# A change to a kernel

A Trainium2 kernel in raw Bass. Each change is traced through the code before it is run; then its result is given, and at the end why.

## The inputs

From the reference program:

~~~python
kernel_name = 'mk_early_fusion_d1_tok_img768_r4_188ae3'
~~~

The reference program's inputs, by name, type and shape:

~~~text
x: float32 [8, 3, 112, 112]
txt: float32 [8, 128, 192]
L0_tok_W: float32 [768, 192]
L0_tok_b: float32 [192]
L0_tok_positions: float32 [1, 192, 14, 14]
L0_tok_cls_embedding: float32 [1, 1, 192]
L0_attn_e: float32 [2, 512, 192]
L0_attn_p: float32 [2, 512, 192]
L0_attn_ln_w: float32 [192]
L0_attn_W_qk: float32 [12, 192]
L0_attn_W_o: float32 [192, 2304]
L0_attn_wte: float32 [50257, 192]
L0_ffn_gate_w: float32 [192, 16]
L0_ffn_gate_b: float32 [16]
L0_ffn_bias: float32 [16]
L0_ffn_Wu: float32 [16, 192, 128]
L0_ffn_bu: float32 [16, 128]
L0_ffn_Wg: float32 [16, 192, 128]
L0_ffn_bg: float32 [16, 128]
L0_ffn_Wd: float32 [16, 128, 192]
L0_ffn_bd: float32 [16, 192]
L0_ffn_sWu: float32 [192, 128]
L0_ffn_sbu: float32 [128]
L0_ffn_sWg: float32 [192, 128]
L0_ffn_sbg: float32 [128]
L0_ffn_sWd: float32 [128, 192]
L0_ffn_sbd: float32 [192]
~~~

## The kernel

This version passes the check below. Parts that the changes do not touch are left out, as marked.

~~~python
import math
from contextlib import ExitStack
import numpy as np
import concourse.bass as bass
from concourse import mybir
F32 = mybir.dt.float32
F32R = mybir.dt.float32r
BF16 = mybir.dt.bfloat16
ALU = mybir.AluOpType
ACT = mybir.ActivationFunctionType
AX = mybir.AxisListType
P = 128
EPS = 1e-5
MASKED = -1e30
NEVER = -3e38
class Tally:
    def __init__(self, sem):
        self.sem, self.base, self.n = sem, 0, 0
    @property
    def at(self):
        return self.base + self.n
    def mark(self, ins):
        ins.then_inc(self.sem, 1)
        self.n += 1
def early_fusion_kernel(nc, x, txt, tok_W, tok_b, tok_pos, tok_cls, ln_w, W_qk, W_o, wte,
                        gate_w, gate_b, bias, experts, bdown, rows, out):
    PAIRS, _, KX, _ = x.shape
    B = 2 * PAIRS
    NTXT, _, E = txt.shape
    NPOS = 49
    NIMG = 1 + NPOS
    S = NIMG + NTXT
    TAIL = S - P
    NH = W_qk.shape[1] // 2
    EB = E - P
    V = wte.shape[0]
    NW, _, WX = experts.shape
    NE = NW - 1
    HID = P
    GRP = 4
    UPB = NH // GRP
    UPP = 2 * UPB
    SP = P + 64
    CW = 2 * S
    TT = 2 * TAIL
    COLS = [(0, P), (CW - P, P), (P, TT)]
    NCH = NH * E // P
    SCALE = float(E) ** -0.5
    WROWS = V // P
    WR = 14
    NCHUNK = WROWS // WR
    WREST = V - P * WROWS
    assert TAIL <= 64 and EB == 64 and WX == 4 * HID + E + 2 and WROWS == WR * NCHUNK and NH == GRP * UPB
    assert PAIRS == 4 and KX == 6 and NPOS <= 64
    NT = 3 * PAIRS
    TG = NE // 2
    TOPK = 4
    ROUTE = 2.5
    KEPT = 8
    WAH0 = 3
    RING = 4
    STEPS = NW
    with ExitStack() as ctx:
        def sb(name, shape, dt=F32):
            return ctx.enter_context(nc.sbuf_tensor(name, shape, dt))
        def sem(name):
            return ctx.enter_context(nc.semaphore(name))
        bank = [ctx.enter_context(nc.psum_tensor(f"bank{n}", [P, 512], F32)) for n in range(8)]
# ... lines 69 to 83 left out
        tokb = sb("tokb", [P, E])
        sizes = (("area_a", 2 * NH * SP), ("area_b", 2 * NH * SP), ("area_o", NCH * CW), ("area_w", 2 * WR * E),
                 ("area_k", KEPT * WX))
        with ExitStack() as plain:
            area_a, area_b, area_o, area_w, area_k = [plain.enter_context(nc.sbuf_tensor(n, [P, c], F32)) for n, c in sizes]
        round_a, round_b, round_o, round_w, round_k = [ctx.enter_context(nc.sbuf_tensor(n + "_r", [P, c], F32R))
                                                       for n, c in sizes]
        def part_of(area, at, *shape):
            n = 1
            for d in shape[1:]:
                n *= d
            names = "abcd"[:len(shape) - 1]
            dims = {c: d for c, d in zip(names, shape[1:])}
            return area[0:shape[0], at:at + n].rearrange(f"p ({' '.join(names)}) -> p {' '.join(names)}", **dims)
        woT = sb("woT", [P, NCH, E])
        w2 = sb("w2", [P, 2, NH])
        w2a, w2b = w2[:, 0], w2[:, 1]
        ROWS = [slice(0, 64), slice(64, P)]
        SIDE = [bank[n][:, 0:2 * P] for n in range(2)]
        SIDE_TAIL = [bank[n][:, 2 * P:2 * P + S] for n in range(2)]
# ... lines 104 to 111 left out
        R = sb("R", [P, NT, E])
# ... lines 113 to 129 left out
        pT1 = sb("pT1", [P, GRP, TAIL])
        oT = part_of(area_o, 0, P, NCH, CW)
        ximg = area_o[:, 0:PAIRS * KX * P].rearrange("p (i k t) -> p i k t", i=PAIRS, k=KX)
        wbar = sb("wbar", [P, 3, E])
        wrest = sb("wrest", [P, E])
        avg = sb("avg", [P, 2])
        cbc = sb("cbc", [P, E])
        xf = hin[:].rearrange("p b c e -> p (b c e)").rearrange("p (i t e) -> p i t e", i=PAIRS, t=3)
        lg = sb("lg", [P, 3, NE])
        mx = sb("mx", [P, 3])
        sc = sb("sc", [P, 3, NE])
        ebase = sb("ebase", [P, 3, NE])
        sel = sb("sel", [P, 3, NE])
        gs = sb("gs", [P, 3, TG])
        top8 = sb("top8", [P, 3, 8])
        above = sb("above", [P, 3, NE])
        tied = sb("tied", [P, 3, NE])
        room = sb("room", [P, 3])
        PAD = 8
        scan = sb("scan", [P, 2, 3, PAD + NE])
        wts = sb("wts", [P, NT, NW])
        emb_bank = [bank[n] for n in (6, 5, 4, 7)]
        in_a = area_a.shape[1] // WX
        def expert_at(e, plain):
            kept, a, b = (area_k, area_a, area_b) if plain else (round_k, round_a, round_b)
            region, n = (kept, e) if e < KEPT else (a, e - KEPT) if e < KEPT + in_a else (b, e - KEPT - in_a)
            return region[:, n * WX:(n + 1) * WX]
        def wx(e):
            return expert_at(e, True)
        wah_early = sb("wah_early", [P, WAH0, 2, HID], F32R)
        wah_late = part_of(round_o, 0, P, NW - WAH0, 2, HID)
        def wah(e):
            return wah_early[:, e] if e < WAH0 else wah_late[:, e - WAH0]
        def wa(e):
            return wx(e)[:, 0:2 * HID].rearrange("p (c k) -> p c k", c=2)
        def wb(e):
            return wx(e)[:, 2 * HID:4 * HID].rearrange("p (c k) -> p c k", c=2)
        def wal(e):
            return expert_at(e, False)[:, 0:2 * HID].rearrange("p (c k) -> p c k", c=2)
        def wbs(e):
            return expert_at(e, False)[:, 2 * HID:4 * HID].rearrange("p (c k) -> p c k", c=2)
        def wdn(e):
            return wx(e)[:, 4 * HID:4 * HID + E]
        def bcol(e, c):
            return wx(e)[:, 4 * HID + E + c:4 * HID + E + c + 1]
        wbt = sb("wbt", [P, 2, 2, HID], F32R)
        at = (NW - KEPT - in_a) * WX
# ... lines 177 to 201 left out
        xnT_psum = sem("xnT_psum")
        xnT_ready = sem("xnT_ready")
        qa_ready = sem("qa_ready")
        qb_ready = sem("qb_ready")
# ... lines 206 to 214 left out
        pv_done = sem("pv_done")
        ot_act = sem("ot_act")
        ot_dve = sem("ot_dve")
        wo_done = sem("wo_done")
        proj_read = sem("proj_read")
        wte_in = [sem("wte_in_even"), sem("wte_in_odd")]
# ... lines 221 to 258 left out
        def _(sp):
            TM = P - NIMG
            def text_in(n, b0, b1):
                sp.dma_start(hin[NIMG:P, b0:b1, 0, :], txt[0:TM, b0:b1, :]).then_inc(s_text[n], 16)
                sp.dma_start(hin[0:TAIL, b0:b1, 1, :], txt[TM:NTXT, b0:b1, :]).then_inc(s_text[n], 16)
# ... lines 264 to 272 left out
            for k in range(2):
                sp.dma_start(htail[TAIL * k:TAIL * k + TAIL, :, :], txt[TM:NTXT, k::2, :]).then_inc(s_text[1], 16)
            sp.dma_start(woT[:], W_o).then_inc(s_wo, 16)
            sp.dma_start(gwa[:], gate_w[0:P, :]).then_inc(s_small2, 16)
            sp.dma_start(gwb[:], gate_w[P:2 * P, :]).then_inc(s_small2, 16)
# ... lines 278 to 281 left out
            for e in range(KEPT):
                sp.dma_start(wx(e), experts[e]).then_inc(w_in[e], 16)
            sp.wait_ge(scores_of[1], UPP * PAIRS)
            for e in range(KEPT, NW):
                sp.dma_start(wx(e), experts[e]).then_inc(w_in[e], 16)
# ... lines 287 to 300 left out
        def _(pool):
# ... lines 302 to 350 left out
            def rstd(n, count):
                pool.wait_ge(var_ready, count)
                pool.tensor_tensor(rs[:, 0:n], ve[:, 0:n], mhalf[:, 0:n], ALU.pow).then_inc(rstd_ready, 1)
            def add_rows(c):
                side = c % 2
                if c >= 2:
                    pool.wait_ge(wte_in[side], 16 * (c // 2))
                    pool.dma_start(wacc[:, side], wte_v[c], accum_op=ALU.add,
                                   max_dma_last_dim=4 * WR * E // 2).then_inc(wte_in[side], 16)
                else:
                    pool.dma_start(wacc[:, side], wte_v[c]).then_inc(wte_in[side], 16)
# ... lines 362 to 380 left out
            def x_low_a(i):
                pool.wait_ge(xfT_act, 4 * i + 2)
                pool.tensor_tensor(xal[:, i % 2], fa, xah[:, i % 2].bitcast(F32), ALU.subtract).then_inc(x_low, 1)
            def x_low_b(i):
                pool.wait_ge(xfT_act, 4 * i + 4)
                pool.tensor_tensor(xbl[:, i % 2], fb, xbh[:, i % 2].bitcast(F32), ALU.subtract).then_inc(x_low, 1)
            def exps_of_gates(i, part, parts):
                if part == 0:
                    pool.wait_ge(nmx_ready, i + 1)
                at = slice(NE // parts * part, NE // parts * (part + 1))
                done = pool.tensor_tensor(sc[:, :, at], ebase[:, :, at], lg[:, :, at], ALU.pow)
                if part == parts - 1:
                    done.then_inc(gexp, 1)
            def w_low(e):
                pool.wait_ge(wh_ready, 2 * e + 1)
                pool.tensor_tensor(wal(e), wa(e), wah(e).bitcast(F32), ALU.subtract).then_inc(wal_ready, 1)
# ... lines 397 to 402 left out
            w_low(2)
            pool.wait_ge(scores_of[1], UPP * PAIRS)
            pool.memset(wT[:], 0.0).then_inc(wT_zero, 1)
            for i in range(PAIRS):
# ... lines 407 to 422 left out
        def _(act):
# ... lines 424 to 428 left out
            def turn_out(b, bt):
                act.wait_ge(xnT_psum, bt + 1)
                act.activation(xa[:, b, :], bank[7][:, 0:SP], ACT.Copy).then_inc(xnT_ready, 1)
                act.activation(xb[0:64, b, :], bank[7][0:64, SP:2 * SP], ACT.Copy)
                act.activation(xb[64:P, b, :], bank[7][0:64, SP:2 * SP], ACT.Copy).then_inc(xnT_ready, 1)
            def exps(u, U):
                sl = u % 2
                for k in range(2):
                    act.wait_ge(max_of[k], U + 1)
                    for j in range(2):
                        n = 2 * k + j
                        act.activation(pm[:, sl, n, :], SIDE[k][:, j * P:(j + 1) * P], ACT.Exp,
                                       bias=nmax[:, sl, n:n + 1], accum_out=psums[:, sl, n:n + 1])
                    act.activation(pt[:, sl, k, :], SIDE_TAIL[k], ACT.Exp, bias=nmax[:, sl, 4 + k:5 + k],
                                   accum_out=psums[:, sl, 4 + k:5 + k]).then_inc(exp_of[k], 1)
            def prob_out(u, U):
                act.wait_ge(turned_main, U + 1)
                at = 0 if u < UPB else TAIL
                act.activation(pT0[:, :, at:at + P], bank[2][:, :].rearrange("p (j t) -> p j t", j=GRP),
                               ACT.Copy).then_inc(probT_main, 1)
            def mix_out(u, U):
                g, b = u % UPB, u // UPB
                act.wait_ge(pv_done, 3 * U + 2)
                act.activation(oT[:, 6 * g:6 * g + 2, b * S:(b + 1) * S],
                               bank[4][:, 0:2 * S].rearrange("p (j t) -> p j t", j=2), ACT.Copy).then_inc(ot_act, 1)
            def queries_b(b, bt, groups):
                for g in groups:
                    for h in range(GRP * g, GRP * g + GRP):
                        side = ROWS[h % GRP // 2]
                        last = act.activation(qb[side, b, :, h, :], xb[side, b, :].rearrange("p (c t) -> p c t", c=3),
                                              ACT.Copy, scale=w2b[side, h:h + 1])
                    last.then_inc(qb_ready, 1)
            turn_out(0, 0)
            act.wait_ge(xnT_ready, 2)
            act.wait_ge(s_w2, 1)
            queries_b(0, 0, [0])
# ... lines 465 to 468 left out
            def features_a(i):
                act.wait_ge(xfT_psum, 2 * i + 1)
                act.activation(fa, bank[7][:, 0:CW], ACT.Copy).then_inc(xfT_act, 1)
                act.activation(xah[:, i % 2], bank[7][:, 0:CW], ACT.Copy).then_inc(xfT_act, 1)
            def features_b(i):
                act.wait_ge(xfT_psum, 2 * i + 2)
                act.activation(fb, bank[7][:, 0:CW], ACT.Copy).then_inc(xfT_act, 1)
                act.activation(xbh[:, i % 2], bank[7][:, 0:CW], ACT.Copy).then_inc(xfT_act, 1)
            def rows_out(i):
                act.wait_ge(wT_psum, i + 1)
                act.wait_ge(wT_zero, 1)
                act.activation(wT[0:NW, i % 2, :], bank[7][0:NW, 0:CW], ACT.Copy).then_inc(wT_ready, 1)
            def w_high(e):
                act.wait_ge(w_in[e], 16)
                act.activation(wah(e), wa(e), ACT.Copy).then_inc(wh_ready, 1)
                if e >= 2:
                    act.wait_ge(wbs_ready, e - 1)
                act.activation(wbt[:, e % 2], wb(e), ACT.Copy, scale=sign[:, 0:1]).then_inc(wh_ready, 1)
            def silu(n, e):
                sl = n % 2
                act.wait_ge(up_ready, n + 1)
                if n >= 2:
                    act.wait_ge(hid_ready, n - 1)
                act.activation(sil[:, sl, :], bank[sl][:, 0:CW], ACT.Silu, bias=bcol(e, 0)).then_inc(silu_ready, 1)
            def pair(i, last):
                U = UPP * i
                for u in range(UPP - 1):
                    exps(u + 1, U + u + 1)
                    if u >= 1:
                        mix_out(u - 1, U + u - 1)
                    prob_out(u, U + u)
                    if i == 0 and u < UPB:
                        act.wait_ge(xnT_ready, 4)
                        queries_b(1, 1, [u])
                    if u == 4 and not last:
                        turn_out(0, 2 * i + 2)
                    if u == 3 and last:
                        w_high(0)
                    if u == 4 and last:
                        features_a(0)
                        w_high(1)
                    if u == 4 and not last:
                        act.wait_ge(xnT_ready, 4 * i + 6)
                        queries_b(0, 2 * i + 2, [0])
                mix_out(4, U + 4)
                prob_out(5, U + 5)
                if last:
                    features_b(0)
                if not last:
                    turn_out(1, 2 * i + 3)
                if not last:
                    exps(0, U + 6)
                mix_out(5, U + 5)
                if not last:
                    act.wait_ge(xnT_ready, 4 * i + 8)
                    queries_b(0, 2 * i + 2, [1, 2])
                    queries_b(1, 2 * i + 3, range(UPB))
            for i in range(PAIRS - 1):
                pair(i, False)
            pair(PAIRS - 1, True)
            w_high(2)
            act.wait_ge(nmx_ready, 1)
            act.activation(sc[:], lg[:], ACT.Exp).then_inc(gexp, 1)
            rows_out(0)
            act.wait_ge(wo_done, 2 * PAIRS)
            for i in range(PAIRS):
                for k in range(STEPS):
                    silu(STEPS * i + k, k)
                    if i == 0 and k + WAH0 < NW:
                        w_high(k + WAH0)
                    if i + 1 < PAIRS:
                        if k == 3:
                            features_a(i + 1)
                        if k == 4:
                            features_b(i + 1)
                        if k == 14:
                            rows_out(i + 1)
            act.wait_ge(out_read, 3 * PAIRS)
            act.dma_start(out[PAIRS - 1, :, 2, :], R[:, 3 * PAIRS - 1, :]).then_inc(last_out, 16)
        @block.tensor
        def _(pe):
            def embed(i):
                pe.wait_ge(s_x[i], 16)
                for k in range(KX):
                    last = pe.matmul(emb_bank[i][:, 0:E], ximg[:, i, k, :], wtok[:, k, :], start=(k == 0), stop=(k == KX - 1))
                last.then_inc(s_embps, 1)
            def keep_awake(count):
                for _ in range(count):
                    pe.matmul(bank[0][:, 0:E], wrest[:, 0:P], wrest[:], start=True, stop=True)
            pe.wait_ge(pool_own, 4)
            keep_awake(6)
# ... lines 560 to 563 left out
            def turn_in(b, bt, i):
                pe.wait_ge(z_ready, 2 * i + b + 1)
                if i == 1:
                    pe.wait_ge(s_hin, PAIRS)
                if not isinstance(bt, int) or bt:
                    pe.wait_ge(xnT_ready, 2 * bt)
                pe.transpose(bank[7][:, 0:P], z[:, b, 0, 0:P], ident[:])
                pe.transpose(bank[7][:, P:SP], z[0:64, b, 1, 0:P], ident[0:64, 0:64])
                pe.transpose(bank[7][0:64, SP:SP + P], z[:, b, 0, P:E], ident[:])
                pe.transpose(bank[7][0:64, SP + P:2 * SP], z[0:64, b, 1, P:E], ident[0:64, 0:64]).then_inc(xnT_psum, 1)
            def scores(u, U):
                g, b = u % UPB, u // UPB
                h = GRP * g
                mains = [m.rearrange("p (j t) -> p j t", j=2) for m in SIDE]
                splits = [m.rearrange("p (j c t) -> p j c t", j=2, c=2) for m in SIDE]
                for k in range(2):
                    at = slice(h + 2 * k, h + 2 * k + 2)
                    if U:
                        pe.wait_ge(exp_of[k], U)
                    pe.matmul(splits[k], xa[:, b, 0:P], qa[:, b, 0:2, at, :].rearrange("p c j t -> p j c t"),
                              start=True, stop=False, skip_group_check=True)
                    pe.matmul(SIDE_TAIL[k], qa[:, b, 2, at, :].rearrange("p j t -> p (j t)"), xa[:, b, 0:S],
                              start=False, stop=False, skip_group_check=True)
                for k in range(2):
                    pe.matmul(mains[k], identb[:], cmask[:].rearrange("p (a t) -> p a t", a=1).broadcast_to([P, 2, P]),
                              start=False, stop=False, skip_group_check=True)
                    pe.matmul(SIDE_TAIL[k][:, P:S], identb[:], tmask[:, 0:TAIL], start=False, stop=False,
                              skip_group_check=True)
                for k in range(2):
                    at, side = slice(h + 2 * k, h + 2 * k + 2), ROWS[k]
                    pe.matmul(splits[k], xb[side, b, 0:P], qb[side, b, 0:2, at, :].rearrange("p c j t -> p j c t"),
                              start=False, stop=True, skip_group_check=True)
                for k in range(2):
                    at, side = slice(h + 2 * k, h + 2 * k + 2), ROWS[k]
                    pe.matmul(SIDE_TAIL[k], qb[side, b, 2, at, :].rearrange("p j t -> p (j t)"), xb[side, b, 0:S],
                              start=False, stop=True, skip_group_check=True).then_inc(scores_of[k], 1)
            def queries_in(bt, g):
                pe.wait_ge(qa_ready, UPB * bt + g + 1)
                pe.wait_ge(qb_ready, UPB * bt + g + 1)
            def turn_probs(u, U):
                sl = u % 2
                pe.wait_ge(prob_main, U + 1)
                for j in range(GRP):
                    last = pe.transpose(bank[2][:, j * P:(j + 1) * P], pm[:, sl, j, :], ident[:])
                last.then_inc(turned_main, 1)
                pe.wait_ge(prob_tail, U + 1)
                for k in range(2):
                    pe.transpose(bank[3][:, k * P:(k + 1) * P], pt[:, sl, k, 0:P], ident[:])
                    last = pe.transpose(bank[3][0:TAIL, (2 + k) * P:(3 + k) * P], pt[:, sl, k, P:S], ident[:])
                last.then_inc(turned_tail, 1)
            def mix(u, U, i):
                b = u // UPB
                tl = slice(P, S) if b == 0 else slice(0, TAIL)
                pe.wait_ge(probT_main, U + 1)
                pe.wait_ge(probT_tail, 2 * U + 2)
                if u == 0:
                    if not isinstance(i, int) or i:
                        pe.wait_ge(proj_read, 3 * i)
                if U == 0:
                    pe.wait_ge(s_hin, 3)
                if u % UPB == 0:
                    pe.wait_ge(xn_ready, 2 * i + b + 1)
                if U:
                    pe.wait_ge(ot_dve, 2 * U - 1)
                halves = [bank[6][64 * jj:64 * jj + 64, 0:2 * S].rearrange("p (q t) -> p q t", q=2) for jj in range(2)]
                for jj, o in enumerate(halves):
                    pe.matmul(o, xn[:, b, 0, P:E], pT0[:, jj:GRP:2, :], start=True, stop=True)
                for jj, o in enumerate(halves):
                    last = pe.matmul(o[:, :, tl], xn[:, b, 1, P:E], pT1[:, jj:GRP:2, :], start=False,
                                     stop=True, skip_group_check=True)
                last.then_inc(pv_done, 1)
                for q in range(2):
                    if U:
                        pe.wait_ge(*((ot_act, U) if q == 0 else (ot_dve, 2 * U)))
                    o = bank[4 + q][:, 0:2 * S].rearrange("p (j t) -> p j t", j=2)
                    pe.matmul(o, xn[:, b, 0, 0:P], pT0[:, 2 * q:2 * q + 2, :], start=True, stop=True)
                    pe.matmul(o[:, :, tl], xn[:, b, 1, 0:P], pT1[:, 2 * q:2 * q + 2, :], start=False,
                              stop=True, skip_group_check=True).then_inc(pv_done, 1)
            def turn_a(i):
                pe.wait_ge(xf_ready, i + 1)
                if i:
                    pe.wait_ge(wT_ready, i)
                for t, (at, n) in enumerate(COLS):
                    last = pe.transpose(bank[7][:, at:at + n], xf[0:n, i, t, 0:P], ident[0:n, 0:n])
                last.then_inc(xfT_psum, 1)
            def turn_b(i):
                pe.wait_ge(xfT_act, 4 * i + 2)
                for t, (at, n) in enumerate(COLS):
                    last = pe.transpose(bank[7][:, at:at + n], xf[0:n, i, t, P:2 * P], ident[0:n, 0:n])
                last.then_inc(xfT_psum, 1)
            def gate(i):
                pe.wait_ge(xfT_act, 4 * i + 4)
                for t, (at, n) in enumerate(COLS):
                    o = bank[7][0:n, t * NE:(t + 1) * NE]
                    pe.matmul(o, fa[:, at:at + n], gwa[:], start=True, stop=False)
                    last = pe.matmul(o, fb[:, at:at + n], gwb[:], start=False, stop=True)
                last.then_inc(gate_psum, 1)
            def turn_rows(i):
                pe.wait_ge(wts_ready, i + 1)
                for t, (at, n) in enumerate(COLS):
                    last = pe.transpose(bank[7][0:NW, at:at + n], wts[0:n, 3 * i + t, :], ident[0:n, 0:n])
                last.then_inc(wT_psum, 1)
            def project(U, last_pair=False):
                pe.wait_ge(ot_act, U + UPP)
                pe.wait_ge(ot_dve, 2 * (U + UPB))
                for t, (at, n) in enumerate(COLS):
                    if t == 1:
                        pe.wait_ge(ot_dve, 2 * (U + UPP))
                    o = bank[4][:, t * E:(t + 1) * E] if t < 2 else bank[5][0:TT, 0:E]
                    for c in range(NCH):
                        last = pe.matmul(o, oT[:, c, at:at + n], woT[:, c, :], start=(c == 0), stop=(c == NCH - 1))
                    if t >= 1:
                        last.then_inc(wo_done, 1)
                    if t == 1 and last_pair:
                        turn_rows(0)
            turn_in(0, 0, 0)
            turn_in(1, 1, 0)
            pe.wait_ge(s_pad, 1)
            queries_in(0, 0)
            scores(0, 0)
            embed(1)
            def mean():
                pe.wait_ge(wsum_ready, 1)
                pe.wait_ge(wte_rest, 16)
                pe.wait_ge(xnT_ready, 2 * B)
                parts = [wacc[:, 0, r, :] for r in range(4)] + [wrest[:]]
                for o, at, m in ((bank[7][:, 0:1], 0, P), (bank[7][0:64, 1:2], P, 64), (bank[7][64:P, 1:2], P, 64)):
                    for k, part in enumerate(parts):
                        last = pe.matmul(o, part[:, at:at + m], vmean[:], start=(k == 0), stop=(k == len(parts) - 1))
                last.then_inc(avg_psum, 1)
            def mean_projected():
                pe.wait_ge(avg_ready, 1)
                pe.wait_ge(wbar_ready, 1)
                for c in range(3):
                    last = pe.matmul(bank[7][:, E:2 * E], avg[:, c // 2:c // 2 + 1].broadcast_to([P, P]), wbar[:, c, :],
                                     start=(c == 0), stop=(c == 2))
                last.then_inc(c_psum, 1)
            def pair(i, last):
                U = UPP * i
                for u in range(UPP - 1):
                    queries_in(2 * i + (u + 1) // UPB, (u + 1) % UPB)
                    scores(u + 1, U + u + 1)
                    if u >= 1:
                        mix(u - 1, U + u - 1, i)
                    if i == 0 and u == 0:
                        embed(2)
                    if i == 0 and u == 1:
                        pe.wait_ge(xnT_ready, 4)
                        embed(3)
                    if u == 1 and last:
                        mean()
                    if u == 2 and last:
                        mean_projected()
                    turn_probs(u, U + u)
                    if u == 4 and last:
                        turn_a(0)
                    if u == 4 and not last:
                        turn_in(0, 2 * i + 2, i + 1)
                mix(4, U + 4, i)
                turn_probs(5, U + 5)
                if last:
                    turn_b(0)
                if not last:
                    turn_in(1, 2 * i + 3, i + 1)
                    queries_in(2 * i + 2, 0)
                    scores(0, U + 6)
                mix(5, U + 5, i)
                if last:
                    pe.wait_ge(s_small2, 80)
                    gate(0)
                    project(U, True)
                else:
                    project(U)
            pe.wait_ge(s_wo, 16)
            for i in range(PAIRS - 1):
                pair(i, False)
            pair(PAIRS - 1, True)
            def products(dst, c, i, e):
                o, p = dst[:, 0:CW], i % 2
                high, low, both = wah(e)[:, c], wal(e)[:, c], wbs(e)[:, c]
                pe.matmul(o, high, xah[:, p], start=True, stop=False)
                pe.matmul(o, high, xal[:, p], start=False, stop=False)
                pe.matmul(o, low, xah[:, p], start=False, stop=False)
                pe.matmul(o, both, xbh[:, p], start=False, stop=False)
                return pe.matmul(o, both, xbl[:, p], start=False, stop=True)
            def up_gate(n):
                sl, i, e = n % 2, n // STEPS, n % STEPS
                if i == 0:
                    pe.wait_ge(wh_ready, 2 * e + 2)
                    pe.wait_ge(wal_ready, e + 1)
                    pe.wait_ge(wbs_ready, e + 1)
                if e == 0:
                    pe.wait_ge(xfT_act, 4 * i + 4)
                    pe.wait_ge(x_low, 2 * i + 2)
# ... lines 758 to 763 left out
            def out_of(t, n):
                return bank[4][:, t * E:(t + 1) * E] if t < 2 else bank[5][0:n, 0:E]
            def down_biases(i):
                pe.wait_ge(wT_ready, i + 1)
                pe.wait_ge(*((out_read, 3 * i) if i else (proj_read, 3 * PAIRS)))
                for t, (at, n) in enumerate(COLS):
                    pe.matmul(out_of(t, n), wT[:, i % 2, at:at + n], bdx[:], start=(t != 1), stop=False, skip_group_check=True)
            def down(n):
                sl, e = n % 2, n % STEPS
                pe.wait_ge(hid_ready, n + 1)
                for t, (at, rows_) in enumerate(COLS):
                    last = pe.matmul(out_of(t, rows_), hidT[:, sl, at:at + rows_], wdn(e), start=False,
                                     stop=(e == STEPS - 1), skip_group_check=True)
                last.then_inc(down_done, 1)
            up_gate(0)
            for i in range(PAIRS):
                for k in range(STEPS):
# ... lines 781 to 783 left out
                    if i + 1 < PAIRS:
# ... lines 785 to 790 left out
                        if k == 13:
                            turn_rows(i + 1)
                    if k == 0:
                        down_biases(i)
                    down(n)
        @block.vector
        def _(dve):
            own = Tally(dve_own)
            def link(ins):
                own.mark(ins)
                dve.wait_ge(dve_own, own.at)
# ... lines 802 to 813 left out
            def embeds_out(i):
                dve.wait_ge(s_embps, i + 1)
                for half in range(2):
                    rows = slice(64 * half, 64 * half + NPOS)
                    last = dve.tensor_tensor(hin[0:NPOS, 2 * i + half, 0, :], emb_bank[i][rows, 0:E], postab[rows, :], ALU.add)
                last.then_inc(s_hin, 1)
            def stats_begin(tiles, add, done=()):
                n = len(tiles)
                for t, src in enumerate(tiles):
                    if t not in done:
                        own.mark(dve.bn_stats(st[0:src.shape[0], t, :], src))
                dve.wait_ge(dve_own, own.at)
                dve.memset(pause[:], 0.0)
                for t, src in enumerate(tiles):
                    own.mark(dve.bn_aggr(mv[0:src.shape[0], t, :], st[0:src.shape[0], t, :]))
                dve.wait_ge(dve_own, own.at)
                dve.tensor_scalar(ve[:, 0:n], mv[:, 0:n, 1], add, None, ALU.add).then_inc(var_ready, 1)
            def norm_begin(h, done=()):
                stats_begin([h[:, 0, 0, :], h[:, 0, 1, :], h[:, 1, 0, :], h[:, 1, 1, :]], EPS * EPS / (1.0 + EPS), done)
            def norm_end(i, h, batches=range(2)):
                dve.wait_ge(rstd_ready, i + 1)
                for b in batches:
                    for t in range(2):
                        own.mark(dve.tensor_scalar(z[:, b, t, :], h[:, b, t, :], mv[:, 2 * b + t, 0:1],
                                                   rs[:, 2 * b + t:2 * b + t + 1], ALU.subtract, ALU.mult))
                    dve.wait_ge(dve_own, own.at)
                    dve.tensor_tensor(z[:, b], z[:, b], lnw[:].rearrange("p (a e) -> p a e", a=1)
                                      .broadcast_to([P, 2, E]), ALU.mult).then_inc(z_ready, 1)
            def keep(b, i):
                dve.wait_ge(z_ready, 2 * i + b + 1)
                dve.tensor_copy(xn[:, b], z[:, b]).then_inc(xn_ready, 1)
            def queries(b, bt, groups=range(UPB)):
                dve.wait_ge(xnT_ready, 2 * bt + 2)
                for g in groups:
                    heads = slice(GRP * g, GRP * g + GRP)
                    keys = xa[:, b, :].rearrange("p (c a t) -> p c a t", c=3, a=1).broadcast_to([P, 3, GRP, 64])
                    scales = w2a[:, heads].rearrange("p (c j t) -> p c j t", c=1, t=1).broadcast_to([P, 3, GRP, 64])
                    dve.tensor_tensor(qa[:, b, :, heads, :], keys, scales, ALU.mult).then_inc(qa_ready, 1)
            def maxima(u, U):
                sl = u % 2
                for k in range(2):
                    dve.wait_ge(scores_of[k], U + 1)
                    dve.tensor_reduce(nmax[:, sl, 2 * k:2 * k + 2], SIDE[k].rearrange("p (j t) -> p j t", j=2), AX.X,
                                      ALU.max, negate=True)
                    dve.tensor_reduce(nmax[:, sl, GRP + k:GRP + k + 1], SIDE_TAIL[k], AX.X, ALU.max,
                                      negate=True).then_inc(max_of[k], 1)
            def divide(u, U):
                sl = u % 2
                for k in range(2):
                    dve.wait_ge(exp_of[k], U + 1)
                link(dve.reciprocal(rsum[:], psums[:, sl, :]))
                dve.tensor_tensor(pm[:, sl], pm[:, sl],
                                  rsum[:, 0:GRP].rearrange("p (j a) -> p j a", a=1).broadcast_to([P, GRP, P]),
                                  ALU.mult).then_inc(prob_main, 1)
                dve.tensor_tensor(pt[:, sl], pt[:, sl],
                                  rsum[:, GRP:GRP + 2].rearrange("p (j a) -> p j a", a=1).broadcast_to([P, 2, S]),
                                  ALU.mult).then_inc(prob_tail, 1)
            def tails_out(u, U):
                at = P if u < UPB else 0
                dve.wait_ge(turned_tail, U + 1)
                dve.tensor_copy(pT0[:, :, at:at + TAIL], bank[3][:, 0:2 * P].rearrange("p (j t) -> p j t", j=GRP)
                                [:, :, 0:TAIL]).then_inc(probT_tail, 1)
                dve.tensor_copy(pT1[0:TAIL, :, :], bank[3][0:TAIL, 2 * P:4 * P].rearrange("p (j t) -> p j t", j=GRP)
                                [:, :, 0:TAIL]).then_inc(probT_tail, 1)
            def mix_out(u, U):
                g, b = u % UPB, u // UPB
                dve.wait_ge(pv_done, 3 * U + 1)
                dve.tensor_copy(oT[:, 6 * g + 2:6 * g + 6:3, b * S:(b + 1) * S],
                                bank[6][:, 0:2 * S].rearrange("p (q t) -> p q t", q=2)).then_inc(ot_dve, 1)
                dve.wait_ge(pv_done, 3 * U + 3)
                dve.tensor_copy(oT[:, 6 * g + 3:6 * g + 5, b * S:(b + 1) * S],
                                bank[5][:, 0:2 * S].rearrange("p (j t) -> p j t", j=2)).then_inc(ot_dve, 1)
            def residual(i):
                for t in range(3):
                    dve.wait_ge(wo_done, 2 * i + (1 if t < 2 else 2))
                    n, m = COLS[t][1], t // 2
                    src = bank[4][:, t * E:(t + 1) * E] if t < 2 else bank[5][0:n, 0:E]
                    old = hin[:, 2 * i + t, 0, :] if t < 2 else htail[0:n, i, :]
                    dve.scalar_tensor_tensor(out=R[0:n, 3 * i + t, :], in0=src, scalar=nreg[0:n, m:m + 1], in1=old,
                                             op0=ALU.mult, op1=ALU.add).then_inc(proj_read, 1)
            def logits(i):
                dve.wait_ge(gate_psum, i + 1)
                own.mark(dve.tensor_tensor(lg[:, 0:2, :], bank[7][:, 0:2 * NE].rearrange("p (t e) -> p t e", t=2),
                                           gbb[:].rearrange("p (a e) -> p a e", a=1).broadcast_to([P, 2, NE]), ALU.add))
                dve.tensor_tensor(lg[0:TT, 2, :], bank[7][0:TT, 2 * NE:3 * NE], gbb[0:TT, :],
                                  ALU.add).then_inc(gate_ready, 1)
            def tiles_of(i):
                return [R[0:COLS[t][1], 3 * i + t, :] for t in range(3)]
            def correct(i):
                dve.wait_ge(proj_read, 3 * (PAIRS if i > 1 else PAIRS - 1))
                tiles = tiles_of(i)
                for t in range(3):
                    n, m = COLS[t][1], t // 2
                    own.mark(dve.scalar_tensor_tensor(out=tiles[t], in0=cbc[0:n, :], scalar=nnreg[0:n, m:m + 1],
                                                      in1=tiles[t], op0=ALU.mult, op1=ALU.add))
                dve.wait_ge(dve_own, own.at)
                stats_begin(tiles, EPS)
            def experts_in(i):
                dve.wait_ge(rstd_ready, PAIRS + i + 1)
                tiles = tiles_of(i)
                for t in range(3):
                    n = COLS[t][1]
                    dve.tensor_scalar(xf[0:n, i, t, 0:E], tiles[t], mv[0:n, t, 0:1], rs[0:n, t:t + 1],
                                      ALU.subtract, ALU.mult)
                    last = dve.tensor_scalar(xf[0:n, i, t, E:2 * P], tiles[t][:, P:E], mv[0:n, t, 0:1],
                                             rs[0:n, t:t + 1], ALU.subtract, ALU.mult)
                last.then_inc(xf_ready, 1)
            def w_stack(e):
                dve.wait_ge(wh_ready, 2 * e + 2)
                dve.scalar_tensor_tensor(out=wbs(e), in0=wb(e), scalar=upper[:, 0:1],
                                         in1=wbt[:, e % 2].bitcast(F32), op0=ALU.mult, op1=ALU.add).then_inc(wbs_ready, 1)
            def weigh(n):
                m = n - n // STEPS - 1
                dve.wait_ge(silu_ready, n + 1)
                dve.wait_ge(wbc_in[m % RING], 16 * (m // RING + 1))
                dve.tensor_tensor(sil[:, n % 2, :], sil[:, n % 2, :], wbc[:, m % RING, :], ALU.mult).then_inc(weighted, 1)
            def fuse(n):
                sl, e = n % 2, n % STEPS
                dve.wait_ge(gt_ready, n + 1)
                if e:
                    dve.wait_ge(weighted, n - n // STEPS)
                else:
                    dve.wait_ge(silu_ready, n + 1)
                if n >= 2:
                    dve.wait_ge(down_done, n - 1)
                dve.scalar_tensor_tensor(out=hidT[:, sl, :], in0=bank[2 + sl][:, 0:CW], scalar=bcol(e, 1),
                                         in1=sil[:, sl, :], op0=ALU.add, op1=ALU.mult).then_inc(hid_ready, 1)
            def finish(i):
                dve.wait_ge(down_done, STEPS * (i + 1))
                for t in range(3):
                    n = COLS[t][1]
                    src = bank[4][:, t * E:(t + 1) * E] if t < 2 else bank[5][0:n, 0:E]
                    dve.tensor_tensor(R[0:n, 3 * i + t, :], src, R[0:n, 3 * i + t, :], ALU.add).then_inc(out_read, 1)
            dve.wait_ge(s_text[0], 48)
            for t in (1, 3):
# ... lines 949 to 965 left out
            def rows(v, n):
                return v.rearrange("p (t a) -> p t a", a=1).broadcast_to([P, 3, n])
            def softmax_start(i):
                dve.wait_ge(gate_ready, i + 1)
                dve.wait_ge(dve_own, own.at)
                link(dve.tensor_reduce(mx[:], lg[:], AX.X, ALU.max))
                dve.tensor_tensor(lg[:], lg[:], rows(mx[:], NE), ALU.subtract).then_inc(nmx_ready, 1)
            def softmax_end(i):
                dve.wait_ge(gexp, i + 1)
                link(dve.tensor_reduce(mx[:], sc[:], AX.X, ALU.add))
                link(dve.reciprocal(mx[:], mx[:]))
                link(dve.tensor_tensor(sc[:], sc[:], rows(mx[:], NE), ALU.mult))
                link(dve.tensor_tensor(sel[:], sc[:],
                                       rbias[:].rearrange("p (a e) -> p a e", a=1).broadcast_to([P, 3, NE]), ALU.add))
                link(dve.tensor_reduce(gs[:], sel[:].rearrange("p t (g a) -> p t g a", a=2), AX.X, ALU.add))
            def first_four(v, n):
                a, c = above[:, :, 0:n], tied[:, :, 0:n]
                for t in range(3):
                    own.mark(dve.max(out=top8[:, t, :], in_=v[:, t, 0:n]))
                dve.wait_ge(dve_own, own.at)
                fourth = top8[:, :, TOPK - 1:TOPK].broadcast_to([P, 3, n])
# ... lines 987 to 1000 left out
                link(dve.tensor_tensor(a, a, c, ALU.add))
            def choose_groups():
                first_four(gs, TG)
                pairs = above[:, :, 0:TG].rearrange("p t (g a) -> p t g a", a=1).broadcast_to([P, 3, TG, 2])
                link(dve.tensor_tensor(sel[:].rearrange("p t (g a) -> p t g a", a=2),
                                       sel[:].rearrange("p t (g a) -> p t g a", a=2), pairs, ALU.mult))
                link(dve.tensor_scalar(gs[:], above[:, :, 0:TG], -1.0, -NEVER, ALU.add, ALU.mult))
                pairs = gs[:].rearrange("p t (g a) -> p t g a", a=1).broadcast_to([P, 3, TG, 2])
                link(dve.tensor_tensor(sel[:].rearrange("p t (g a) -> p t g a", a=2),
                                       sel[:].rearrange("p t (g a) -> p t g a", a=2), pairs, ALU.add))
            def choose_experts(i):
                first_four(sel, NE)
                dve.scalar_tensor_tensor(out=wts[:, 3 * i:3 * i + 3, 0:NE], in0=above[:], scalar=ROUTE, in1=sc[:], op0=ALU.mult,
                                         op1=ALU.mult).then_inc(wts_ready, 1)
            def pair(i, last, norms, sums=False):
                U = UPP * i
                for u in range(UPP - 1):
                    divide(u, U + u)
                    maxima(u + 1, U + u + 1)
                    if u >= 1:
                        mix_out(u - 1, U + u - 1)
                    if i == 0 and u < 2:
                        embeds_out(2 + u)
                    tails_out(u, U + u)
                    if u == 4 and not last:
                        queries(0, 2 * i + 2, [0])
                    if i == 0 and u < UPB:
                        queries(1, 1, [u])
                    if i == 0 and u == 0:
                        dve.wait_ge(s_text[1], 64)
                        dve.wait_ge(s_hin, 2)
                        norm_begin(hin[:, 2:4])
                    if sums:
                        if u < 3:
                            link(dve.tensor_tensor(wbar[:], woT[:, 0:3, :] if u == 0 else wbar[:],
                                                   woT[:, 3 * u + 3:3 * u + 6, :], ALU.add))
                        else:
                            done = dve.tensor_tensor(wbar[:], wbar[:], woT[:, 3 * u + 3:3 * u + 6, :], ALU.add)
                            if u == 3:
                                link(done)
                            else:
                                done.then_inc(wbar_ready, 1)
                    if last:
# ... lines 1044 to 1060 left out
                    if not last:
                        at = u - (2 if i == 0 else 1)
                        if at in (0, 1):
                            norm_end(i + 1, hin[:, 2 * i + 2:2 * i + 4], [at])
                divide(5, U + 5)
                mix_out(4, U + 4)
                if not last:
                    keep(0, i + 1)
                tails_out(5, U + 5)
                if not last:
                    maxima(0, U + 6)
                mix_out(5, U + 5)
                if not last:
                    queries(0, 2 * i + 2, [1, 2])
                    keep(1, i + 1)
                    queries(1, 2 * i + 3)
                    if norms:
                        norm_begin(hin[:, 2 * i + 4:2 * i + 6])
                else:
                    w_stack(0)
                    w_stack(1)
                    logits(0)
                    softmax_start(0)
                    w_stack(2)
                    softmax_end(0)
                    choose_groups()
                    choose_experts(0)
                residual(i)
            for i in range(PAIRS - 1):
                pair(i, False, i + 2 < PAIRS, i + 2 == PAIRS)
            pair(PAIRS - 1, True, False)
            for i in range(PAIRS):
                for k in range(STEPS):
                    n = STEPS * i + k
                    if k:
                        weigh(n)
                    fuse(n)
                    if i == 0 and k + WAH0 < NW:
                        w_stack(k + WAH0)
                    if k == 0 and i:
                        finish(i - 1)
                    if i + 1 < PAIRS:
                        if k == 1:
                            experts_in(i + 1)
                        if k == 5:
                            logits(i + 1)
                            softmax_start(i + 1)
                        if k == 10:
                            softmax_end(i + 1)
                        if k == 11:
                            choose_groups()
                        if k == 12:
                            choose_experts(i + 1)
                        if k == 14 and i + 2 < PAIRS:
                            correct(i + 2)
            finish(PAIRS - 1)
_INS = ['x', 'txt', 'L0_tok_W', 'L0_tok_b', 'L0_tok_positions', 'L0_tok_cls_embedding', 'L0_attn_ln_w', 'L0_attn_W_qk',
        'L0_attn_W_o', 'L0_attn_wte', 'L0_ffn_gate_w', 'L0_ffn_gate_b', 'L0_ffn_bias', 'experts', 'bdown']
_OUTS = [((4, 128, 3, 192), 'float32')]
def _patches(x):
    b, c, h, w = x.shape
    g = h // 16
    t = x.reshape(b, c, g, 16, g, 16).transpose(0, 2, 4, 1, 3, 5).reshape(b // 2, 2, g * g, c * 2, P)
    out = np.zeros((b // 2, P, c * 2, 2, 64), x.dtype)
    out[..., 0:g * g] = t.transpose(0, 4, 3, 1, 2)
    return out.reshape(b // 2, P, c * 2, P)
def _positions(pos):
    e, h = pos.shape[1:3]
    t = pos[0, :, 0::2, 0::2].reshape(e, -1).T
    out = np.zeros((2, 64, e), pos.dtype)
    out[:, 0:t.shape[0]] = t
    return out.reshape(P, e)
def _head_scales(w):
    out = np.zeros((P, 2, w.shape[0]), w.dtype)
    out[:, 0] = w[:, 0:P].T
    out[0:64, 1] = out[64:P, 1] = w[:, P:].T
    return out.reshape(P, -1)
def _head_rows(w):
    e = w.shape[0]
    t = w.T.reshape(-1, 2, e, e)
    low = t[:, :, P:].reshape(-1, 1, P, e)
    return np.concatenate([t[:, :, 0:P], low], axis=1).reshape(-1, P, e).transpose(1, 0, 2)
_LAID = {'x': _patches, 'txt': lambda t: t.transpose(1, 0, 2), 'L0_tok_W': lambda w: w.reshape(-1, P, w.shape[1]).transpose(1, 0, 2),
         'L0_tok_positions': _positions, 'L0_attn_W_qk': _head_scales, 'L0_attn_W_o': _head_rows}
def _experts(Wu, bu, Wg, bg, Wd, sWu, sbu, sWg, sbg, sWd):
    up, gt, dn = [np.concatenate([s[None], w]) for s, w in ((sWu, Wu), (sWg, Wg), (sWd, Wd))]
    b1, b2 = [np.concatenate([s[None], w])[:, :, None] for s, w in ((sbu, bu), (sbg, bg))]
    low = np.concatenate([up[:, P:], gt[:, P:]], axis=2)
    return np.concatenate([up[:, 0:P], gt[:, 0:P], np.concatenate([low, low], axis=1), dn, b1, b2], axis=2)
def _tokens(r):
    out = np.zeros((8, 178, 192), r.dtype)
    for b in range(8):
        i, k = b // 2, b % 2
        out[b, 1:50], out[b, 0] = r[i, 0:49, k], r[i, 49, k]
        out[b, 50:P], out[b, P:] = r[i, 50:P, k], r[i, 50 * k:50 * k + 50, 2]
    return out
def kernel(**inputs):
    import numpy as _np
    import concourse.bacc as _bacc
    from concourse import mybir as _mybir
    from concourse.bass_utils import run_bass_kernel_spmd as _run
    nc = _bacc.Bacc("TRN2", target_bir_lowering=False, num_devices=1)
    arrays, args = {}, []
    given = {name: _np.asarray(a) for name, a in inputs.items()}
# ... lines 1165 to 1169 left out
    for name in _INS:
        a = _np.ascontiguousarray(_LAID[name](given[name]) if name in _LAID else given[name])
        arrays[f"in_{name}_dram"] = a
        args.append(nc.dram_tensor(f"in_{name}_dram", a.shape, _mybir.dt.from_np(a.dtype), kind="ExternalInput").ap())
    args.append(nc.dram_tensor("gate_rows", [4, 16, 356], _mybir.dt.float32).ap())
    for i, (shape, dtype) in enumerate(_OUTS):
        dt = _mybir.dt.from_np(_np.dtype(dtype))
        args.append(nc.dram_tensor(f"out_{i}_dram", shape, dt, kind="ExternalOutput").ap())
# ... lines 1178 to 1181 left out
~~~

## The check

Each version is built for the chip and then run in the instruction-level simulator with its race detector on. The run must end, and the outputs must be finite and agree with the reference within bounds. A version can fail by a data race, a semaphore race, a deadlock, NaN or inf, wrong values, a read of memory that it has not written, or a refusal by the build. The simulator fills memory that was never written with NaN and refuses most reads of bytes that still belong to an earlier tile.

## Change 1, to the kernel above

~~~diff
--- before.py
+++ after.py
@@ -150,6 +150,10 @@
         wts = sb("wts", [P, NT, NW])
         emb_bank = [bank[n] for n in (6, 5, 4, 7)]
         in_a = area_a.shape[1] // WX
+        def projected(i, t):
+            if t == 2:
+                return bank[5][0:TT, 0:E]
+            return bank[7][:, 0:E] if t == 0 and i < PAIRS - 1 else bank[4][:, t * E:(t + 1) * E]
         def expert_at(e, plain):
             kept, a, b = (area_k, area_a, area_b) if plain else (round_k, round_a, round_b)
             region, n = (kept, e) if e < KEPT else (a, e - KEPT) if e < KEPT + in_a else (b, e - KEPT - in_a)
@@ -530,7 +534,7 @@
             act.wait_ge(nmx_ready, 1)
             act.activation(sc[:], lg[:], ACT.Exp).then_inc(gexp, 1)
             rows_out(0)
-            act.wait_ge(wo_done, 2 * PAIRS)
+            act.wait_ge(wo_done, 3 * PAIRS)
             for i in range(PAIRS):
                 for k in range(STEPS):
                     silu(STEPS * i + k, k)
@@ -663,19 +667,22 @@
                 for t, (at, n) in enumerate(COLS):
                     last = pe.transpose(bank[7][0:NW, at:at + n], wts[0:n, 3 * i + t, :], ident[0:n, 0:n])
                 last.then_inc(wT_psum, 1)
-            def project(U, last_pair=False):
-                pe.wait_ge(ot_act, U + UPP)
-                pe.wait_ge(ot_dve, 2 * (U + UPB))
-                for t, (at, n) in enumerate(COLS):
-                    if t == 1:
-                        pe.wait_ge(ot_dve, 2 * (U + UPP))
-                    o = bank[4][:, t * E:(t + 1) * E] if t < 2 else bank[5][0:TT, 0:E]
-                    for c in range(NCH):
-                        last = pe.matmul(o, oT[:, c, at:at + n], woT[:, c, :], start=(c == 0), stop=(c == NCH - 1))
-                    if t >= 1:
-                        last.then_inc(wo_done, 1)
-                    if t == 1 and last_pair:
-                        turn_rows(0)
+            def project(i, t):
+                at, n = COLS[t]
+                if t == 0:
+                    pe.wait_ge(ot_act, UPP * i + UPB)
+                    pe.wait_ge(ot_dve, 2 * (UPP * i + UPB))
+                    if i == PAIRS - 1:
+                        pe.wait_ge(ot_act, UPP * PAIRS)
+                    else:
+                        pe.wait_ge(xnT_ready, 4 * i + 8)
+                if t == 1:
+                    pe.wait_ge(ot_act, UPP * (i + 1))
+                    pe.wait_ge(ot_dve, 2 * UPP * (i + 1))
+                o = projected(i, t)
+                for c in range(NCH):
+                    last = pe.matmul(o, oT[:, c, at:at + n], woT[:, c, :], start=(c == 0), stop=(c == NCH - 1))
+                last.then_inc(wo_done, 1)
             turn_in(0, 0, 0)
             turn_in(1, 1, 0)
             pe.wait_ge(s_pad, 1)
@@ -703,6 +710,8 @@
                 for u in range(UPP - 1):
                     queries_in(2 * i + (u + 1) // UPB, (u + 1) % UPB)
                     scores(u + 1, U + u + 1)
+                    if u == 0 and i:
+                        project(i - 1, 2)
                     if u >= 1:
                         mix(u - 1, U + u - 1, i)
                     if i == 0 and u == 0:
@@ -731,9 +740,11 @@
                 if last:
                     pe.wait_ge(s_small2, 80)
                     gate(0)
-                    project(U, True)
-                else:
-                    project(U)
+                project(i, 0)
+                project(i, 1)
+                if last:
+                    turn_rows(0)
+                    project(i, 2)
             pe.wait_ge(s_wo, 16)
             for i in range(PAIRS - 1):
                 pair(i, False)
@@ -883,11 +894,11 @@
                 dve.wait_ge(pv_done, 3 * U + 3)
                 dve.tensor_copy(oT[:, 6 * g + 3:6 * g + 5, b * S:(b + 1) * S],
                                 bank[5][:, 0:2 * S].rearrange("p (j t) -> p j t", j=2)).then_inc(ot_dve, 1)
-            def residual(i):
-                for t in range(3):
-                    dve.wait_ge(wo_done, 2 * i + (1 if t < 2 else 2))
+            def residual(i, tiles):
+                for t in tiles:
+                    dve.wait_ge(wo_done, 3 * i + (max(t, 1) if i == PAIRS - 1 else t) + 1)
                     n, m = COLS[t][1], t // 2
-                    src = bank[4][:, t * E:(t + 1) * E] if t < 2 else bank[5][0:n, 0:E]
+                    src = projected(i, t)
                     old = hin[:, 2 * i + t, 0, :] if t < 2 else htail[0:n, i, :]
                     dve.scalar_tensor_tensor(out=R[0:n, 3 * i + t, :], in0=src, scalar=nreg[0:n, m:m + 1], in1=old,
                                              op0=ALU.mult, op1=ALU.add).then_inc(proj_read, 1)
@@ -1019,6 +1030,8 @@
                     maxima(u + 1, U + u + 1)
                     if u >= 1:
                         mix_out(u - 1, U + u - 1)
+                    if u == 0 and i:
+                        residual(i - 1, [2])
                     if i == 0 and u < 2:
                         embeds_out(2 + u)
                     tails_out(u, U + u)
@@ -1085,7 +1098,7 @@
                     softmax_end(0)
                     choose_groups()
                     choose_experts(0)
-                residual(i)
+                residual(i, range(3) if last else range(2))
             for i in range(PAIRS - 1):
                 pair(i, False, i + 2 < PAIRS, i + 2 == PAIRS)
             pair(PAIRS - 1, True, False)
~~~

### Trace

1. The diff, hunk by hunk.
 - `projected(i, t)`: a new helper. t=2 gives bank 5, t=0 gives bank 7 columns 0:E when i<3, and the rest go to bank 4.
 - ACT: the wait before the expert loop goes from `wo_done` 8 to 12.
 - PE `project(i, t)`: one tile per call, with new waits, and `wo_done` rises once per tile.
 - PE `pair`, u==0 and i: `project(i - 1, 2)` is deferred into the next pair.
 - PE `pair`, end: tiles 0 and 1. The last pair adds `turn_rows(0)` and then tile 2.
 - DVE `residual(i, tiles)`: new `wo_done` thresholds and source.
 - DVE `pair`, u==0 and i: `residual(i - 1, [2])`.
 - DVE `pair`, end: range(2), or range(3) for the last pair.

2. Shapes. NIMG=50, S=178, TAIL=50, CW=356, TT=100, E=192. COLS is (0,128), (228,128), (128,100). UPB=3, UPP=6, PAIRS=4. All outputs of `projected` fit one 512-column bank: bank 4 uses 0:384 and bank 7 uses 0:192. The matmuls write fp32 PSUM and DVE reads one PSUM input per instruction, with `old` in SBUF. Both are legal.

3. `wo_done` counts. Each pair now adds 3 in the order t=0, 1, 2, so after pair i's tile t the value is 3i+t+1. For i=0 the residual waits are 1, 2, then 3. For i=1 they are 4, 5, 6, and for i=2 they are 7, 8, 9. For i=3, `max(t, 1)` gives 11, 11, 12. The total of 12 equals ACT's `3 * PAIRS`. Only PE increments it, and matmuls complete in program order, so no other increment can meet a wait. The printed waiters all carry the new count.

4. Does tile 0 of pairs 0 to 2 overwrite bank 7 while ACT still reads it? The last bank 7 writer before it is `turn_in(1, 2i+3, i+1)`, and its reader is `turn_out(1, 2i+3)`, which ends with the second `xnT_ready` increment. Two increments per turn and 2i+4 turns give 4i+8, which is exactly `pe.wait_ge(xnT_ready, 4 * i + 8)`. For i=0, 1, 2 that is 8, 12, 16. The unmarked `xb[0:64]` copy precedes the final copy on a strict FIFO engine. Bank 7 was also used by `embed(3)`, whose reader increments `s_hin`; `turn_in` with i==1 waits for `s_hin` 4 before this point.

5. Who writes bank 7 next, and has DVE's residual tile 0 finished reading? In pair i+1 the candidates are `turn_in(0, ...)` at u==4, or `mean()` at u==1 in the last pair. `mean()` comes after `mix(0, U, 3)` in the same trip, and that mix runs `pe.wait_ge(proj_read, 3 * i)` = 9. Nine covers residual(2) tiles 0, 1 and 2. In pair 1 the value is 3, and u==4 is later than u==1. The read is therefore closed by that wait before any rewrite of bank 7.

6. Bank 4. In pairs 0 to 2 only tile 1 writes it, after `ot_act` 6(i+1), so ACT's `mix_out(5)` has finished its read. In pair 3 tile 0 also writes bank 4, and its branch waits `ot_act` 24, which is the full total. DVE reading tile 0 while PE writes tile 1 would collide in pair 3. The residual's threshold of 11 holds DVE until both are complete. In pairs 0 to 2 DVE may read bank 7 during the writing of bank 4, and those are different banks.

7. Bank 5. `project(i, 2)` writes it. Its previous reader is DVE `mix_out(5)`, covered by `ot_dve` 12(i+1) waited in tile 1 on the same queue. Its next writer is the q=1 matmul of `mix(0)` in the following pair, after `proj_read` 3(i+1). `residual(i, [2])` has then been counted. Banks 0 to 3, used by `scores(1)` and `turn_probs`, are separate.

8. oT hazards. Tile 0 reads columns 0:128, all of batch 0. It waits `ot_act` 6i+3 and `ot_dve` 2(6i+3), meaning units 0 to 2 are copied by both engines. Batch 1 units still write columns 178:356, which are disjoint. Tile 1 reads 228:356 and tile 2 reads 128:228, and both follow the full counts. Could the next pair's `mix_out(0)` overwrite columns while the deferred tile 2 reads them? That copy waits on `pv_done` from `mix(0)`, which itself waits for `proj_read` 3(i+1), reachable only after tile 2's `wo_done`. That orders them by semaphore.

9. Can the deferral deadlock? Take pair 1, u=0. PE runs `queries_in(2, 1)`, `scores(1)`, `project(0, 2)`, `turn_probs(0)`. DVE runs `divide(0)`, `maxima(1)`, `residual(0, [2])`, `tails_out(0)`. `maxima(1)` needs `scores(1)`, which precedes the projection. The residual needs `wo_done` 3, and PE issues it without needing anything DVE does later. `turn_probs(0)` needs `prob_main` and `prob_tail` from `divide(0)`, already past. At u=1 the mix needs `proj_read` 3, which DVE reaches in u=0, while `tails_out(0)` supplies `probT_tail`. The queries for group 1 come from DVE before its residual at the end of pair 0. Pairs 2 and 3 have the same form with 6 and 9.

10. End of a non-last pair. PE's tile 0 needs ACT's `turn_out(1, 2i+3)`, which ACT does before `exps(0, U + 6)`. `turn_in(1)` was issued by PE earlier. ACT's `mix_out(5)` needs `pv_done` from `mix(5)`, also issued before the projection. No cycle appears.

11. Last pair: `gate(0)`, tile 0, tile 1, `turn_rows(0)`, tile 2. `turn_rows(0)` waits `wts_ready` 1. DVE reaches `choose_experts(0)` before its residual, given `gate_psum` and ACT's `gexp`. ACT then does `rows_out(0)` before waiting for 12, and PE issues tile 2 straight after `turn_rows`. `down_biases(0)` waits `proj_read` 12, all of it attainable.

12. Data under the deferred residual. It reads `htail[0:100, i, :]`, which the expert-side writes do not name. Tiles 0 and 1 read hin batches 2i and 2i+1. The xf view of pair i occupies those same batches, since 3·256 = 768 = 2·384. xf(0) is overwritten only after pair 0's residual, and xf(3) only after residual(3). `correct(0)` and `correct(1)` wait `proj_read` 9, reached on DVE at u==0 of pair 3, ahead of the `if last:` block of that trip. That avoids DVE waiting on its own later work. `correct(2)` waits 12, and its call is in the expert loop.

13. `wah_late` shares area_o with oT. ACT writes it after `wo_done` 12, the end of tile 2. A value of 8 would have released it too early, and the hunk changed it. Pool's bodies, parts of `up_gate` and the `if last:` block are left out, so any wait on `wo_done` there cannot be checked; no printed line shows one.

14. Weighing. No fault was found. The riskiest new access is tile 0 in bank 7: `xnT_ready` 4i+8 closes it before the write, and `proj_read` 3i in `mix` closes it after the read. The second is the deferred read of oT, closed by that same `proj_read`. The remaining doubt is an unseen waiter with the old count. The forecast is that the version passes.

Verdict before the run: it passes the check (chance of passing: 89 in 100).

### Result

The version passed the check. It also gave the right result on a Trainium2 chip.

## Why change 1 passed

A near version failed with a data race:

~~~text
PsumBankConflict: PSUM bank conflict (core 0): DVE READ(bank4) and the earlier PE WRITE(bank4) both use PSUM bank 4, partitions 0-31, and nothing orders them: the earlier instruction is PE instruction #972 and engine DVE is only synchronized with PE instructions through #956.
Prior Instruction I-2480 :  PE Matmult out=[dt.float32@bank4_set+192:[[512, 128], [1, 192]]] in=[dt.float32@woT_set+2880:[[3456, 128], [1, 192]], dt.float32@area_o_set+5568:[[6408, 128], [1, 128]]] start_tensor_calc=False stop_tensor_calc=False tile_size=(128, 128) tile_position=(0, 0) 
[cut]
~~~

From that version to this one:

~~~diff
--- before.py
+++ after.py
@@ -897,5 +897,5 @@
             def residual(i, tiles):
                 for t in tiles:
-                    dve.wait_ge(wo_done, 3 * i + t + 1)
+                    dve.wait_ge(wo_done, 3 * i + (max(t, 1) if i == PAIRS - 1 else t) + 1)
                     n, m = COLS[t][1], t // 2
                     src = projected(i, t)
~~~

In the last pair, tiles 0 and 1 of the projection share a PSUM bank. `projected` sends tile 0 to bank 7 only for `i < PAIRS - 1`, so with i=3 both tiles go to bank 4, columns 0:192 and 192:384. `project` now increments `wo_done` after every tile. A wait of 3·3+0+1 = 10 would let DVE read tile 0 while PE still writes tile 1. `max(t, 1)` raises the wait to 11, which PE reaches only after tile 1's last matmul.

The near version lacked that term. Its message shows PE writing bank 4 from column 192. `woT` at 2880 = 15·192 and `area_o` at 5568 = 15·356+228 make it chunk 15 of tile 1. DVE is ordered only through #956, sixteen instructions before #972, which is likely tile 0's last matmul. The DVE read is likely residual tile 0 of pair 3.

The Trainium skill's PSUM page gives the deciding rule: two engines on one bank and quadrant at once collide, even at disjoint columns. In the kernel before the change, `if t >= 1:` withheld the increment until tile 1 was done, and residual tiles 0 and 1 both waited for it. In pairs 0 to 2, tile 0 sits in bank 7, so the lower wait is safe there.

The trace in hindsight. Step 6 decided it: it saw that tile 0 and tile 1 share bank 4 in pair 3 and closed this with the threshold 11, whose values 11, 11, 12 step 3 had computed correctly. The near version's message confirms that hazard. Step 12 places `correct(0)` and `correct(1)` in the left-out `if last:` lines, and step 13 leaves Pool's bodies and those lines open. The pass settles, for this program, the doubt about an unseen waiter that kept the old `wo_done` count.

To carry over. When a change splits one completion increment into one per tile, check for each trip, the last included, which PSUM bank each tile uses. A reader on another engine must wait for every write to its bank and quadrant that does not itself wait for the read, not just for its own columns.
